# Attention with per-head slopes, residual normalisation and a gated feed-forward stack

A Trainium2 kernel in raw Bass, and a series of changes to it. Each change is traced through the code, then its result is given.

The attention part walks software-pipelined steps t from -4 to 32 or 33 by queue, on the tensor, scalar and vector engines over 16 head positions k each, and handles several of the 32 batches at different stages within one step. The tensor engine computes one set of scores for the row maxima in three rotating PSUM banks (ps_a) and a second set for the exponentials in four (ps_b), while ps_o collects the weighted values. The scalar engine runs the exponentials and most PSUM copies, the vector engine the maxima, residuals and normalisation, Pool the splitting into high and low parts, and the sync queue most of the DMAs. A_USES and B_USES list the users of each bank in order, and take_a and take_b wait for the last live user before the bank is written again. All order between queues comes from semaphore counts, and ffn then takes over the PSUM banks chunk by chunk for the feed-forward layers.

## The inputs

The reference program's inputs, by name, type and shape:

~~~text
L0_attn_x: float32 [32, 256, 128]
L0_attn_wq: float32 [128, 128]
L0_attn_wk: float32 [128, 128]
L0_attn_wv: float32 [128, 128]
L0_attn_wo: float32 [128, 128]
L0_attn_bo: float32 [128]
L0_ffn_w1_w: float32 [512, 128]
L0_ffn_w1_s: float32 [512]
L0_ffn_w2_w: float32 [512, 128]
L0_ffn_w2_s: float32 [512]
L0_ffn_h1_w: float32 [512, 512]
L0_ffn_h1_s: float32 [512]
L0_ffn_h2_w: float32 [512, 512]
L0_ffn_h2_s: float32 [512]
L0_ffn_w3_w: float32 [128, 512]
L0_ffn_w3_s: float32 [128]
~~~

## The kernel

This version passes the check below. Parts that the changes do not touch are left out, as marked.

~~~python
from contextlib import ExitStack
import numpy as np
import concourse.bass as bass
from concourse import mybir
F32 = mybir.dt.float32
F32R = mybir.dt.float32r
BF16 = mybir.dt.bfloat16
ACT = mybir.ActivationFunctionType
ALU = mybir.AluOpType
AX_X = mybir.AxisListType.X
AX_XY = mybir.AxisListType.XY
P = 128
BATCH = 32
SEQ = 256
D = 128
HEADS = 16
DH = D // HEADS
BLK = SEQ // P
HALF = HEADS // 2
GROUP = 4
VCOLS = 32
HID = 512
KT = HID // P
CHUNK = 512
CB = CHUNK // P
CHUNKS = BATCH * SEQ // CHUNK
EPS = 1e-5
RAW_BUFS = 4
N_PIECES = 11
DMA = 16
PARTS = 3
MPARTS = 2
TERMS = 6
STACK = TERMS * DH
GROUPS = 2
TILE = P // GROUPS
HG = HEADS // GROUPS
HH = HG // 2
KA = STACK + 4
MROW = KA
KB = KA + MPARTS
OCOLS = VCOLS // 2
SLOTS = BLK * HEADS
SPILLS = 5
XT_BUFS = 6
def slopes():
    start = 2.0 ** (-2.0 ** (-(np.log2(HEADS) - 3)))
    return [float(np.float32(start * start ** i)) for i in range(HEADS)]
def wait(eng, sem, value):
    if not isinstance(value, int) or value > 0:
        eng.wait_ge(sem, value)
def wait_apart(eng, sem, value, passed):
    wait(eng, sem, value)
    if not isinstance(value, int):
        eng.sem_inc(passed, 1)
AT = {"v": 2, "wo": 2, "pv 3": 4, "max 0": 6, "turn o": 6, "pv 0": 6, "turn norm": 9, "pv 1": 9, "qk": 12, "max 1": 12, "pv 2": 15}
AHEAD = 4
STACKS = 4
A_USES = [use for k in range(HEADS) for use in (k, *(n for n in ("wo", "turn o") if AT[n] == k))]
B_USES = [use for k in range(HEADS) for use in (k, *(n for n in ("v", "max 0", "turn norm", "qk", "max 1") if AT[n] == k))]
A_BANKS, B_BANKS = 3, 4
def packed(h):
    j, g = divmod(h, GROUP)
    return j // 2 * HALF + g * 2 + j % 2
def a_slot(t, k):
    n = k + AHEAD
    return t + 1 + n // HEADS, n % HEADS
def live(index, count):
    return not isinstance(index, int) or 0 <= index < count
def a_bank(t, use):
    return (t * len(A_USES) + A_USES.index(use)) % A_BANKS
def b_bank(t, use):
    return (t * len(B_USES) + B_USES.index(use)) % B_BANKS
def a_batch(t, use):
    return t - {"wo": 2, "turn o": 1}[use] if isinstance(use, str) else a_slot(t, use)[0]
def b_batch(t, use):
    return t + {"v": 0, "max 0": 1, "max 1": 1, "turn norm": -1, "qk": 4}[use] if isinstance(use, str) else t
def last_use(t, use, uses, banks, batch, first):
    at = t * len(uses) + uses.index(use) - banks
    while at >= first * len(uses):
        t, n = divmod(at, len(uses))
        if live(batch(t, uses[n]), BATCH):
            return t, uses[n]
        at -= banks
    return None
def drive(eng, step, first, loop_from, loop_to, last, unroll):
    for t in range(first, loop_from):
        step(t, t % unroll)
    with eng.Fori(0, (loop_to - loop_from) // unroll, 1) as i:
        for u in range(unroll):
            step(i * unroll + (loop_from + u), (loop_from + u) % unroll)
    for t in range(loop_to, last + 1):
        step(t, t % unroll)
class Carried:
    def __init__(self, nc, ctx):
        def sb(name, shape, dt=F32):
            return ctx.enter_context(nc.sbuf_tensor(name, shape, dt))
        def sem(name):
            return ctx.enter_context(nc.semaphore(name))
# ... lines 100 to 116 left out
        self.ps_a = [ctx.enter_context(nc.psum_tensor(f"ps_a{i}", [P, 512], F32)) for i in range(A_BANKS)]
        self.ps_b = [ctx.enter_context(nc.psum_tensor(f"ps_b{i}", [P, 512], F32)) for i in range(B_BANKS)]
        self.ps_o = ctx.enter_context(nc.psum_tensor("ps_o", [P, 512], F32))
# ... lines 120 to 138 left out
def load_chunk(sp, x1_dram, c, dst, signal):
    for n in range(CHUNK // SEQ):
        sp.dma_start(dst[:, n * BLK:(n + 1) * BLK, :],
                     x1_dram.rearrange("(c n) p a d -> c p n a d", n=CHUNK // SEQ)[c, :, n, :, :]).then_inc(signal, DMA)
class Tail:
    pass
def attention(nc, block, wts, x, xT, wqT, wkT, wvT, woT, bo, qscale, ident, eye, corner, rows, x1_dram, qk_dram, raw_w, scales,
              carried):
    slope = slopes()
    with ExitStack() as ctx:
        def sb(name, shape, dt=F32):
            return ctx.enter_context(nc.sbuf_tensor(name, shape, dt))
# ... lines 151 to 212 left out
        FIRST, LAST = -4, BATCH + 1
        X_BANK = next(i for i in range(A_BANKS) if all(
# ... lines 215 to 220 left out
        PIECE_FIRST = 2
        piece_at = range(PIECE_FIRST, PIECE_FIRST + N_PIECES)
        assert len(pieces) == N_PIECES
        def raw_piece(n):
            width = pieces[n][2].shape[2]
            return raw[:, n % RAW_BUFS, :].rearrange("p (k n) -> p k n", n=width)
        N_CONST, N_QK_CONST, N_LATE = 3, 3, 3
        FLAG_AT = PIECE_FIRST + N_PIECES + 2
# ... lines 229 to 233 left out
        def _(sp):
# ... lines 235 to 250 left out
            def stack(b, half):
                src = qk_dram[b % 2].rearrange("n r d (g h j) t -> h g (r d) n (j t)", g=GROUPS, h=2)
                for g in range(GROUPS):
                    dst = qk_stack[b % STACKS][g * TILE:g * TILE + STACK, :, half * HH:(half + 1) * HH, :]
                    sp.dma_start(dst.rearrange("p n j t -> p n (j t)"), src[half, g]).then_inc(stacked[b % 2][half], DMA)
            def max_rows(b, i, hf):
                wait(sp, m_split, b * 2 + hf + 1)
                for r in range(MPARTS):
                    dst = qk_stack[i][MROW + r:P:TILE, 0, hf * HH:(hf + 1) * HH, :]
                    sp.dma_start(dst.rearrange("g h (b q) -> g (h b) q", b=BLK),
                                 mrow[hf][:, r, :]).then_inc(m_landed[hf], DMA)
            def step(t, s):
                par = s % 2
# ... lines 264 to 300 left out
                if t == BATCH:
                    sp.wait_ge(carried.xT_done, 1)
                    load_chunk(sp, x1_dram, 1, carried.x_in, carried.xin_landed)
            for t in range(FIRST, LAST + 1):
                step(t, t % STACKS)
                if t == FIRST + 1:
                    for dst, src in ((wv_sb, wvT), (wo_sb, woT), (bo_sb, bo)):
                        sp.dma_start(dst[:], src).then_inc(late_landed, DMA)
        @block.tensor
        def _(pe):
            def take_a(t, use):
                before = last_use(t, use, A_USES, A_BANKS, a_batch, FIRST)
                if before is not None:
                    b = a_batch(*before)
                    if before[1] == "wo":
                        wait(pe, res_done, b + 1)
                    elif before[1] == "turn o":
                        wait(pe, normed, b + 1)
                    else:
                        wait(pe, max_done, b * HEADS + a_slot(*before)[1] + 1)
                return ps_a[a_bank(t, use)]
            def take_b(t, use):
                before = last_use(t, use, B_USES, B_BANKS, b_batch, FIRST)
                if before is not None:
# ... lines 325 to 331 left out
                    elif isinstance(before[1], str):
                        wait(pe, m_copied, b * 2 + int(before[1][-1]) + 1)
                    else:
                        wait(pe, exp_done, b * HEADS + before[1] + 1)
# ... lines 336 to 352 left out
            def scores(t, s, k):
                b_a, h_a = a_slot(t, k)
                i_a = (s + (1 if k < HEADS - AHEAD else 2)) % STACKS
                in_a, in_b = live(b_a, BATCH), live(t, BATCH)
                if in_a:
                    if h_a % HALF == 0:
                        wait(pe, stacked[b_a % 2][h_a // HALF], (b_a // 2 + 1) * GROUPS * DMA)
                    to_a = take_a(t, k)
                if in_b:
                    if k % HALF == 0:
                        wait(pe, m_landed[k // HALF], (t + 1) * MPARTS * DMA)
                    to_b = take_b(t, k)
                for half in range(BLK):
                    for side in range(2):
                        if in_a:
                            score_max(to_a, i_a, h_a, half, side)
                        if in_b:
                            score_exp(to_b, s, k, half, side)
                for sub in range(2):
                    if in_a:
                        mm_a = add_corner(to_a, h_a % GROUPS, 0, sub)
                    if in_b:
                        mm_b = add_corner(to_b, (k ^ 1) % GROUPS, 1, sub)
                if in_a:
                    mm_a.then_inc(scores_a, 1)
                if in_b:
                    mm_b.then_inc(scores_b, 1)
            def pv(b, par, j):
                if j == 0:
                    wait(pe, v_copied, b + 1)
                    wait(pe, o_copied, b)
                wait(pe, exp_done, b * HEADS + GROUP * (j + 1))
                pack, side = divmod(j, 2)
                v_flat = v_aug[par].rearrange("p b h c -> p b (h c)")
                for kb in range(BLK):
                    for g in range(GROUP):
                        h = j * GROUP + g
                        first = packed(h) * VCOLS - side * OCOLS
                        mm = pe.matmul(ps_o[VCOLS * g:VCOLS * (g + 1), pack, :],
                                       v_flat[:, kb, first:first + VCOLS], probs[:, h % HALF, kb * SEQ:(kb + 1) * SEQ],
                                       start=(side == 0 and kb == 0), stop=(side == 1 and kb == BLK - 1),
                                       skip_group_check=True)
                mm.then_inc(pv_done, 1)
            def turn_max(t, hf):
                wait(pe, max_done, (t + 1) * HEADS + (hf + 1) * HALF)
                ps = take_b(t, f"max {hf}")
                if t < 0:
                    pe.wait_ge(neg_set, 1)
                pe.transpose(ps[:, 0:P], neg_sb[:, hf, :], id_sb[:]).then_inc(mT_done, 1)
            def project_v(t):
                wait(pe, xT_landed, (t + 1) * DMA)
                ps = take_b(t, "v")
                for tb in range(BLK):
                    mm = pe.matmul(ps[:, tb * D:(tb + 1) * D], xT_sb[t % XT_BUFS][:, tb * P:(tb + 1) * P],
                                   wv_sb[:], start=True, stop=True, skip_group_check=True)
                mm.then_inc(v_done, 1)
            def project_out(t):
                wait(pe, oT_copied, t - 1)
                ps = take_a(t, "wo")
                for qb in range(BLK):
                    mm = pe.matmul(ps[:, qb * D:(qb + 1) * D], oT_sb[:, qb * P:(qb + 1) * P], wo_sb[:],
                                   start=True, stop=True, skip_group_check=True)
                mm.then_inc(wo_done, 1)
                if t == FLAG_AT:
                    pe.wait_ge(ones_set, 1)
                    pe.wait_ge(lo_marked, 1)
                    pe.matmul(ps[0:VCOLS, SEQ:SEQ + N_PIECES], ones[:], has_lo[:], start=True, stop=True,
                              skip_group_check=True).then_inc(lo_counted, 1)
            def turn_o(t):
                wait(pe, o_copied, t)
                ps = take_a(t, "turn o")
                for qb in range(BLK):
                    for j in range(2):
                        mm = pe.transpose(ps[:, (qb * 2 + j) * P:(qb * 2 + j + 1) * P],
                                          o_sb[:, j, qb * P:(qb + 1) * P], id_sb[:])
                mm.then_inc(o_turned, 1)
            def turn_norm(t):
                wait(pe, normed, t)
                ps = take_b(t, "turn norm")
                for qb in range(BLK):
                    mm = pe.transpose(ps[:, qb * P:(qb + 1) * P], o_norm[:, qb, :], id_sb[:])
                mm.then_inc(oT_done, 1)
            def project_qk(t):
                wait(pe, xT_landed, (t + 5) * DMA)
                if t == FIRST:
                    pe.wait_ge(wq_scaled, 1)
                ps = take_b(t, "qk")
                for n, w in enumerate((wqs_sb, wk_sb)):
                    mm = pe.matmul(ps[:, n * SEQ:(n + 1) * SEQ], w[:], xT_sb[(t + 4) % XT_BUFS][:], start=True, stop=True,
                                   skip_group_check=True)
                mm.then_inc(qk_done, 1)
            def step(t, s):
                par = s % 2
                if t == FIRST + 2:
                    pe.wait_ge(const_landed, N_CONST * DMA)
                    pe.wait_ge(const_set, 2)
                if t == 0:
                    pe.wait_ge(late_landed, N_LATE * DMA)
                if t == BATCH:
                    pe.wait_ge(carried.xin_landed, CHUNK // SEQ * DMA)
                    pe.wait_ge(max_done, BATCH * HEADS)
                    for a in range(CB):
                        mm = pe.transpose(ps_a[X_BANK][:, a * P:(a + 1) * P], carried.x_in[:, a, :], id_sb[:])
                    mm.then_inc(carried.xT_done, 1)
                for k in range(HEADS):
                    scores(t, s, k)
                    if k == AT["v"] and live(t, BATCH):
                        project_v(t)
                    if k == AT["wo"] and live(t - 2, BATCH):
                        project_out(t)
                    if k == (3 if t < 0 else AT["max 0"]) and live(t + 1, BATCH):
                        turn_max(t, 0)
                    if k == AT["turn o"] and live(t - 1, BATCH - 1):
                        turn_o(t)
                    if k == AT["turn norm"] and live(t - 1, BATCH - 1):
                        turn_norm(t)
                    if k == AT["qk"] and live(t + 4, BATCH):
                        project_qk(t)
                    if k == AT["max 1"] and live(t + 1, BATCH):
                        turn_max(t, 1)
                    if k == AT["pv 3"] and live(t - 1, BATCH):
                        pv(t - 1, 1 - par, 3)
                    for j in range(3):
                        if k == AT[f"pv {j}"] and live(t, BATCH):
                            pv(t, par, j)
            for t in range(FIRST, BATCH + 1):
                step(t, t % STACKS)
            tail.turn_o, tail.turn_norm, tail.project_out = turn_o, turn_norm, project_out
        @block.scalar
        def _(act):
            def copy_max(t, hf):
                wait(act, mT_done, (t + 1) * 2 + hf + 1)
                wait(act, m_split, t * 2 + hf + 1)
                nc.scalar.activation(max_f[hf][:], ps_b[b_bank(t, f"max {hf}")][0:BLK * HALF, 0:P],
                                     ACT.Copy).then_inc(m_copied, 1)
            def copy_oT(t):
                wait(act, oT_done, t)
                wait(act, wo_done, t - 1)
                nc.scalar.activation(oT_sb[:], ps_b[b_bank(t, "turn norm")][:, 0:SEQ], ACT.Copy).then_inc(oT_copied, 1)
            def lay_rows(i, n):
                nc.scalar.activation(qk_stack[i][:, n, :, :], rows_sb[:, n, :].unsqueeze(1).broadcast_to([P, HG, SEQ]),
                                     ACT.Copy).then_inc(rows_laid[i], 1)
            def step(t, s):
                par = s % 2
                if t == BATCH:
                    act.wait_ge(carried.xT_done, 1)
                    nc.scalar.activation(carried.x_parts[:, 0, :], ps_a[X_BANK][:], ACT.Copy).then_inc(carried.x_hi, 1)
                for k in range(HEADS):
                    if live(t, BATCH):
                        h = k ^ 1
                        wait(act, scores_b, t * HEADS + k + 1)
                        if k % GROUP == 0:
                            wait(act, pv_done, t * 4 + k // GROUP - 1)
                        nc.scalar.activation(probs[:, h % HALF, :], ps_b[b_bank(t, k)][:], ACT.Exp,
                                             scale=slope[h]).then_inc(exp_done, 1)
                    if k == 2 and live(t, BATCH):
                        wait(act, v_done, t + 1)
                        wait(act, pv_done, (t - 1) * 4)
                        if t < 2:
                            act.wait_ge(v_laid, 4)
                        nc.scalar.activation(v_aug[par][:, :, :, 0:DH],
                                             ps_b[b_bank(t, "v")][:, 0:BLK * D].rearrange("p (a h d) -> p a h d", a=BLK, d=DH),
                                             ACT.Copy).then_inc(v_copied, 1)
                    if k == 3 and live(t - 1, BATCH):
                        wait(act, pv_done, t * 4)
                        wait(act, o_turned, t - 1)
                        nc.scalar.activation(o_sb[:], ps_o[:], ACT.Copy).then_inc(o_copied, 1)
                    if k == 6 and live(t + 1, BATCH):
                        copy_max(t, 0)
                    if k == 9 and live(t - 1, BATCH - 1):
                        copy_oT(t)
                    if k == 12 and live(t + 4, BATCH):
                        wait(act, qk_done, t + 5)
                        wait(act, qk_left, t + 4)
                        nc.scalar.activation(qk_f[:], ps_b[b_bank(t, "qk")][:].rearrange("p (n t) -> p n t", n=2),
                                             ACT.Copy).then_inc(qk_copied, 1)
                    if k == 12 and live(t + 1, BATCH):
                        copy_max(t, 1)
                    if t < FIRST + 3 and k == 12:
                        act.wait_ge(rows_landed, DMA)
                        lay_rows(t - FIRST, 1)
                        if t == FIRST + 2:
                            for i, n in ((2, 0), (3, 0), (3, 1)):
                                lay_rows(i, n)
            for dst, src in ((wq_sb, wqT), (qscale_sb, qscale)):
                act.dma_start(dst[:], src).then_inc(qk_const_landed, DMA)
            for dst, src in ((eye_f, eye), (corner_f, corner), (id_sb, ident)):
                act.dma_start(dst[:], src).then_inc(const_landed, DMA)
            for t in range(FIRST, BATCH + 1):
                step(t, t % STACKS)
            tail.copy_oT = copy_oT
        @block.vector
        def _(dve):
            def lay_rows(i):
                nc.vector.tensor_copy(qk_stack[i][:, 0, :, :], rows_sb[:, 0, :].unsqueeze(1).broadcast_to([P, HG, SEQ])
                                      ).then_inc(rows_laid[i], 1)
# ... lines 549 to 552 left out
            def add_residual(t, par):
                wait(dve, wo_done, t - 1)
                wait(dve, xb_done, t - 1)
                wait(dve, x1_done, t - 3)
                nc.vector.tensor_tensor(res[par][:].rearrange("p a d -> p (a d)"), ps_a[a_bank(t, "wo")][:, 0:BLK * D],
                                        xb_sb[par][:].rearrange("p a d -> p (a d)"), ALU.add).then_inc(res_done, 1)
            def take_stats(t, par):
                wait(dve, res_done, t - 1)
                for a in range(BLK):
                    nc.vector.bn_stats(bn6[:, a, :], res[par][:, a, :]).then_inc(bn_done, 1)
            def sum_stats(t, par):
                wait(dve, bn_done, (t - 1) * BLK)
                for a in range(BLK):
                    nc.vector.bn_aggr(meanvar[par][:, a, :], bn6[:, a, :]).then_inc(stats_done, 1)
# ... lines 567 to 576 left out
            def normalise(t):
                b = t - 1
                packs = ps_a[a_bank(t, "turn o")][:].rearrange("p (i c) -> p i c", c=OCOLS)
                wait(dve, o_turned, b + 1)
                nc.vector.reciprocal(recip[:], packs[:, :, DH]).then_inc(recip_done, 1)
                wait(dve, oT_done, b)
                wait(dve, recip_done, b + 1)
                nc.vector.tensor_tensor(o_norm[:].rearrange("p a (h d) -> p (a h) d", d=DH), packs[:, :, 0:DH],
                                        recip[:].unsqueeze(2).broadcast_to([P, SLOTS, DH]),
                                        ALU.mult).then_inc(normed, 1)
            def step(t, s):
                par = s % 2
                if t == BATCH:
                    dve.wait_ge(carried.x_hi, 1)
                    nc.vector.tensor_tensor(carried.x_parts[:, 1, :], ps_a[X_BANK][:], carried.x_parts[:, 0, :].bitcast(F32),
                                            ALU.subtract).then_inc(carried.x_lo, 1)
                for k in range(HEADS):
                    b_a, h_a = a_slot(t, k)
                    if live(b_a, BATCH):
                        if h_a % HALF == 0:
                            wait(dve, mT_done, b_a * 2 + h_a // HALF - 1)
                        wait(dve, scores_a, b_a * HEADS + h_a + 1)
                        nc.vector.tensor_reduce(negmax[:, h_a // HALF, h_a % GROUPS, h_a % HALF // GROUPS, :],
                                                ps_a[a_bank(t, k)][:].rearrange("p (b k) -> p b k", b=BLK),
                                                AX_X, ALU.max, negate=True).then_inc(max_done, 1)
                    if k == 2 and live(t - 2, BATCH):
                        if t == FLAG_AT:
                            dve.wait_ge(lo_counted, 1)
                            nc.vector.tensor_reduce(carried.flag[:], ps_a[a_bank(t, "wo")][0:1, SEQ:SEQ + N_PIECES], AX_X,
                                                    ALU.max).then_inc(carried.flag_set, 1)
                        add_residual(t, par)
                    if k == 4 and live(t - 2, BATCH):
                        take_stats(t, par)
                    if k == 5 and live(t - 2, BATCH):
                        sum_stats(t, par)
                    if k == 6 and live(t - 1, BATCH):
                        normalise(t)
                    if t == FLAG_AT - 1 and k == 12:
                        dve.wait_ge(lo_seen, N_PIECES)
                        nc.vector.tensor_scalar(has_lo[:], lo_max[:], 0.0, None, ALU.not_equal).then_inc(lo_marked, 1)
                    if t - 1 in piece_at and k == 12:
                        n = t - 1 - PIECE_FIRST
                        dve.wait_ge(raw_split, n + 1)
                        nc.vector.tensor_reduce(lo_max[:, n:n + 1], pieces[n][1].bitcast(F32), AX_XY, ALU.max,
                                                apply_absolute_value=True).then_inc(lo_seen, 1)
# ... lines 622 to 632 left out
        def _(pool):
            for i in range(2):
                nc.gpsimd.memset(v_aug[i][:, :, :, DH + 1:VCOLS], 0.0).then_inc(v_laid, 1)
                nc.gpsimd.memset(v_aug[i][:, :, :, DH:DH + 1], 1.0).then_inc(v_laid, 1)
            nc.gpsimd.memset(carried.minus_half[:], -0.5).then_inc(carried.eps_done, 1)
            nc.gpsimd.memset(ones[:], 1.0).then_inc(ones_set, 1)
            nc.gpsimd.memset(neg_sb[:, :, BLK * HALF:P], 0.0).then_inc(neg_set, 1)
            bo_b = bo_sb[:].unsqueeze(1).broadcast_to([P, BLK, D])
            def load_piece(n):
                if n >= RAW_BUFS:
                    pool.wait_ge(raw_split, n - RAW_BUFS + 1)
                nc.gpsimd.dma_start(raw_piece(n), pieces[n][2]).then_inc(raw_landed[n % RAW_BUFS], DMA)
            def split_piece(n):
                hi, lo, _ = pieces[n]
                pool.wait_ge(raw_landed[n % RAW_BUFS], (n // RAW_BUFS + 1) * DMA)
                nc.gpsimd.tensor_copy(hi, raw_piece(n)).then_inc(raw_hi, 1)
                pool.wait_ge(raw_hi, n + 1)
                nc.gpsimd.tensor_tensor(lo, raw_piece(n), hi.bitcast(F32), ALU.subtract).then_inc(raw_split, 1)
            def split_max(b, hf):
                wait(pool, m_copied, b * 2 + hf + 1)
                wait(pool, m_landed[hf], b * MPARTS * DMA)
                nc.gpsimd.tensor_copy(mrow[hf][:, 0, :], max_f[hf][:]).then_inc(m_first, 1)
                wait(pool, m_first, b * 2 + hf + 1)
                nc.gpsimd.tensor_tensor(mrow[hf][:, 1, :], max_f[hf][:], mrow[hf][:, 0, :], ALU.subtract).then_inc(m_split, 1)
            def split_qk(b, parts):
                wait(pool, qk_copied, b + 1)
                wait(pool, qk_split, b)
                wait(pool, spilled, (b - 1) * SPILLS * DMA)
                nc.gpsimd.tensor_copy(parts[:, 0, :, :], qk_f[:]).then_inc(qk_first, 1)
                wait(pool, qk_first, b + 1)
                nc.gpsimd.tensor_tensor(qk_rest[:], qk_f[:], parts[:, 0, :, :], ALU.subtract).then_inc(qk_left, 1)
                wait(pool, qk_left, b + 1)
                nc.gpsimd.tensor_copy(parts[:, 1, :, :], qk_rest[:]).then_inc(qk_second, 1)
                wait(pool, qk_second, b + 1)
                nc.gpsimd.tensor_tensor(parts[:, 2, :, :], qk_rest[:], parts[:, 1, :, :], ALU.subtract).then_inc(qk_split, 1)
            def step(t, s):
                par = s % 2
                if t + 1 in piece_at:
                    load_piece(t + 1 - PIECE_FIRST)
                if live(t, BATCH):
                    split_max(t, 1)
                if t == -1:
                    split_max(0, 0)
                if live(t + 3, BATCH) and t + 3 > 0:
                    split_qk(t + 3, qk_sb[1 - par])
                if live(t + 1, BATCH) and t >= 0:
                    split_max(t + 1, 0)
                if live(t - 1, BATCH):
                    if t == 1:
                        pool.wait_ge(late_landed, N_LATE * DMA)
                    wait(pool, x_landed, t * DMA)
                    wait(pool, res_done, t - 3)
                    nc.gpsimd.tensor_tensor(xb_sb[1 - par][:], x_sb[1 - par][:], bo_b, ALU.add).then_inc(xb_done, 1)
                if live(t - 2, BATCH - 1):
                    norm_x1(nc, pool, t - 2, par, carried)
                if t in piece_at:
                    split_piece(t - PIECE_FIRST)
            for t in range(FIRST, LAST + 1):
                step(t, t % STACKS)
    return tail
def ffn(nc, block, wts, x1_dram, out, carried, tail):
    (w1h, w1l), (w2h, w2l), (h1h, h1l), (h2h, h2l), (w3h, w3l) = wts
    with ExitStack() as ctx:
        def sb(name, shape, dt=F32):
            return ctx.enter_context(nc.sbuf_tensor(name, shape, dt))
# ... lines 698 to 711 left out
        y_out = sb("y_out", [P, CB, D])
        ps_r, ps_s, ps_x, ps_y = tail.ps_r, tail.ps_s, tail.ps_x, tail.ps_y
        passed = {e: sem(f"passed2_{e}") for e in ("sp", "dve", "pool")}
        xres_landed, out_stored = sem("xres_landed"), sem("out_stored")
        silu_in, up_in, silu_done, gate_done = sem("silu_in"), sem("up_in"), sem("silu_done"), sem("gate_done")
        g1_hi, g1_lo = sem("g1_hi"), sem("g1_lo")
        l2_done, gelu2_done, g2_lo = sem("l2_done"), sem("gelu2_done"), sem("g2_lo")
        l3_done, gelu3_done, g3_lo = sem("l3_done"), sem("gelu3_done"), sem("g3_lo")
        l4_done, y_copied, y_turned = sem("l4_done"), sem("y_copied"), sem("y_turned")
        res_done, bn_done, stats_done = sem("res2_done"), sem("bn2_done"), sem("stats2_done")
        eps_done, rstd_done, out_done = sem("eps2_done"), sem("rstd2_done"), sem("out_done")
        STEPS = dict(first=-1, loop_from=3, loop_to=CHUNKS - 3, last=CHUNKS, unroll=1)
        def tokens(dram, c):
            return dram[c].rearrange("a p d -> p a d")
        out_c = out.rearrange("(c n) (a p) d -> c p n a d", n=CHUNK // SEQ, p=P)
        NB = CHUNK // SEQ
        @block.sync
        def _(sp):
            def step(c, s):
                if live(c - 1, CHUNKS):
                    wait_apart(sp, res_done, c - 1, passed["sp"])
                    load_chunk(sp, x1_dram, c - 1, x_res, xres_landed)
                if live(c - 2, CHUNKS):
                    wait_apart(sp, out_done, c - 1, passed["sp"])
                    for n in range(NB):
                        sp.dma_start(out_c[c - 2, :, n, :, :], y_out[:, n * BLK:(n + 1) * BLK, :]).then_inc(out_stored, DMA)
                if live(c + 3, CHUNKS):
                    wait_apart(sp, xT_done, c + 3, passed["sp"])
                    load_chunk(sp, x1_dram, c + 3, x_in, xin_landed)
                if isinstance(c, int) and c == 0:
                    sp.wait_ge(carried.x1_done, BATCH)
                    sp.dma_start(x1_dram[BATCH - 1], carried.x1_sb[(BATCH - 1) % 2][:]).then_inc(carried.x1_stored, DMA)
                if isinstance(c, int) and c == 1:
                    sp.wait_ge(carried.x1_stored, BATCH * DMA)
            drive(sp, step, **STEPS)
            sp.wait_ge(out_done, CHUNKS)
            for n in range(NB):
                sp.dma_start(out_c[CHUNKS - 1, :, n, :, :], y_out[:, n * BLK:(n + 1) * BLK, :]).then_inc(out_stored, DMA)
            sp.wait_ge(out_stored, CHUNKS * NB * DMA)
        @block.tensor
        def _(pe):
            def product_part(ps, o, wh, wl, ah, al, kt, k):
                w_hi = wh[:, k, o * P:(o + 1) * P]
                a_hi, a_lo = (ah[:, k, :], al[:, k, :]) if kt > 1 else (ah, al)
                pe.matmul(ps[:], w_hi, a_hi, start=(k == 0), stop=False)
                if wl is not None:
                    pe.matmul(ps[:], wl[:, k, o * P:(o + 1) * P], a_hi, start=False, stop=False)
                return pe.matmul(ps[:], w_hi, a_lo, start=False, stop=(k == kt - 1))
            def product(ps, o, wh, wl, ah, al, kt, ready=None):
                for k in range(kt):
                    if ready is not None:
                        ready(k)
                    mm = product_part(ps, o, wh, wl, ah, al, kt, k)
                return mm
            def step(c, s, lows):
                if isinstance(c, int) and c == 0:
                    wait(pe, gate_done, KT)
                    for k in range(KT):
                        wait(pe, g1_lo, k + 1)
                        for o in range(KT):
                            mm = product_part(ps_r[o], o, h1h, lows["h1"], g1h, g1l, KT, k)
                            if k == KT - 1:
                                mm.then_inc(l2_done, 1)
                elif live(c, CHUNKS):
                    for o in range(KT):
                        wait(pe, gelu3_done, (c - 1) * KT + o + 1)
                        ready = (lambda k: wait(pe, g1_lo, c * KT + k + 1)) if o == 0 else None
                        product(ps_r[o], o, h1h, lows["h1"], g1h, g1l, KT, ready).then_inc(l2_done, 1)
                if live(c - 1, CHUNKS):
                    if isinstance(c, int) and c == 1:
                        pe.wait_ge(tail.res_done, BATCH)
                    wait(pe, res_done, c - 1)
                    product(ps_y, 0, w3h, lows["w3"], g3h, g3l, KT,
                            lambda k: wait(pe, g3_lo, (c - 1) * KT + k + 1)).then_inc(l4_done, 1)
                if live(c + 1, CHUNKS):
                    wait(pe, x_lo, c + 2)
                    first = isinstance(c, int) and c == -1
                    if first:
                        pe.wait_ge(tail.o_copied, BATCH)
                        pe.wait_ge(tail.exp_done, BATCH * HEADS)
                    for o in range(KT):
                        if first and o == KT - 1:
                            pe.wait_ge(tail.oT_copied, BATCH)
                        wait(pe, silu_done, (c + 1) * KT + o - 1)
                        product(ps_s[o % 2], o, w1h, lows["w1"], xh, xl, 1).then_inc(silu_in, 1)
                        if live(c, CHUNKS):
                            wait(pe, gelu2_done, c * KT + o + 1)
                        product(ps_r[o], o, w2h, lows["w2"], xh, xl, 1).then_inc(up_in, 1)
                        if first and o == 0:
                            tail.turn_o(BATCH)
# ... lines 802 to 805 left out
                if live(c + 2, CHUNKS):
                    wait(pe, xin_landed, (c + 3) * NB * DMA)
                    wait(pe, x_lo, c + 2)
                    if isinstance(c, int) and c == -1:
                        pe.wait_ge(tail.normed, BATCH)
                    for a in range(CB):
                        mm = pe.transpose(ps_x[:, a * P:(a + 1) * P], x_in[:, a, :], id_sb[:])
                    mm.then_inc(xT_done, 1)
                if live(c - 1, CHUNKS):
                    wait(pe, y_copied, c)
                    for a in range(CB):
                        mm = pe.transpose(ps_y[:, a * P:(a + 1) * P], y_sb[:, a * P:(a + 1) * P], id_sb[:])
                    mm.then_inc(y_turned, 1)
                if live(c, CHUNKS):
                    for o in range(KT):
                        if live(c + 1, CHUNKS):
                            wait(pe, gate_done, (c + 1) * KT + o + 1)
                        else:
                            wait(pe, gelu2_done, c * KT + o + 1)
                        ready = (lambda k: wait(pe, g2_lo, c * KT + k + 1)) if o == 0 else None
                        product(ps_r[o], o, h2h, lows["h2"], g2h, g2l, KT, ready).then_inc(l3_done, 1)
            pe.wait_ge(carried.flag_set, 1)
            any_lo = pe.value_load(carried.flag[:].bitcast(mybir.dt.int32))
# ... lines 829 to 834 left out
        def _(act):
            def gelus(c, layer, in_done, out_hi, prev_use, prev_lo, done):
                for o in range(KT):
                    wait(act, in_done, c * KT + o + 1)
                    wait(act, prev_lo[0], prev_lo[1] + o + 1)
                    if o == 0 and prev_use is not None:
                        wait(act, *prev_use)
                    if layer == 0 and o == 0 and isinstance(c, int) and c == 0:
                        act.wait_ge(carried.stats_done, BATCH * BLK)
                    scale = sc[:, 2 + layer, o:o + 1]
                    nc.scalar.activation(gelu_f[:, o, :], ps_r[o][:], ACT.Gelu, scale=scale)
                    nc.scalar.activation(out_hi[:, o, :], ps_r[o][:], ACT.Gelu, scale=scale).then_inc(done, 1)
            def step(c, s):
                if live(c, CHUNKS):
                    gelus(c, 0, l2_done, g2h, (l3_done, c * KT), (g3_lo, (c - 1) * KT), gelu2_done)
                for o in range(KT):
                    if live(c + 1, CHUNKS):
                        wait(act, silu_in, (c + 1) * KT + o + 1)
                        wait(act, gate_done, c * KT + o + 1)
                        nc.scalar.activation(act_f[:, o, :], ps_s[o % 2][:], ACT.Silu,
                                             scale=sc[:, 0, o:o + 1]).then_inc(silu_done, 1)
                    if o == 1 and isinstance(c, int) and c == -1:
                        tail.copy_oT(BATCH)
                    if o == 1 and live(c - 1, CHUNKS):
                        wait(act, l4_done, c)
                        wait(act, y_turned, c - 1)
                        nc.scalar.activation(y_sb[:], ps_y[:], ACT.Copy, scale=sc3[:, 0:1]).then_inc(y_copied, 1)
                if isinstance(c, int) and c == -1:
                    for o in range(KT):
                        act.wait_ge(gate_done, o + 1)
                        nc.scalar.activation(g1h[:, o, :], gate_f[:, o, :], ACT.Copy).then_inc(g1_hi, 1)
                if live(c + 2, CHUNKS):
                    wait(act, xT_done, c + 3)
                    wait(act, up_in, (c + 2) * KT)
                    nc.scalar.activation(xh, ps_x[:], ACT.Copy).then_inc(x_hi, 1)
                if live(c, CHUNKS):
                    gelus(c, 1, l3_done, g3h, (l4_done, c), (g2_lo, c * KT), gelu3_done)
            act.wait_ge(carried.scales_landed, 5 * DMA)
            drive(act, step, **STEPS)
        @block.vector
        def _(dve):
            def lows(c, hi, lo, done, signal):
                for o in range(KT):
                    wait(dve, done, c * KT + o + 1)
                    nc.vector.tensor_tensor(lo[:, o, :], gelu_f[:, o, :], hi[:, o, :].bitcast(F32),
                                            ALU.subtract).then_inc(signal, 1)
            def normalise(c):
                wait(dve, rstd_done, c + 1)
                wait(dve, out_stored, c * NB * DMA)
                wait_apart(dve, stats_done, (c + 1) * CB, passed["dve"])
                for a in range(CB):
                    ins = nc.vector.tensor_scalar(y_out[:, a, :], res[:, a, :], meanvar[:, a, 0:1],
                                                  rstd[:, a:a + 1], ALU.subtract, ALU.mult)
                ins.then_inc(out_done, 1)
# ... lines 889 to 940 left out
        def _(pool):
            norm_x1(nc, pool, BATCH - 1, (BATCH - 1) % 2, carried)
            def step(c, s):
                if live(c - 1, CHUNKS):
                    wait(pool, out_done, c - 1)
                    wait_apart(pool, stats_done, c * CB, passed["pool"])
                    nc.gpsimd.tensor_scalar(vareps[:], meanvar[:, :, 1], EPS, None, ALU.add).then_inc(eps_done, 1)
                    wait(pool, eps_done, c)
                    nc.gpsimd.tensor_tensor(rstd[:], vareps[:], minus_half[:], ALU.pow).then_inc(rstd_done, 1)
            drive(pool, step, **STEPS)
def build(nc, a, out):
    x1_dram = nc.dram_tensor("x1_scratch", [BATCH, P, BLK, D], F32, kind="Internal").ap()
    qk_dram = nc.dram_tensor("qk_scratch", [2, 2, TERMS, DH, HEADS, SEQ], BF16, kind="Internal").ap()
    with ExitStack() as ctx:
        wts = []
        for name, kt, n in (("w1", 1, HID), ("w2", 1, HID), ("h1", KT, HID), ("h2", KT, HID), ("w3", KT, D)):
            wts.append(tuple(ctx.enter_context(nc.sbuf_tensor(f"{name}_{part}", [P, kt, n], F32R)) for part in ("hi", "lo")))
# ... lines 958 to 978 left out
def shape_constants():
# ... lines 980 to 984 left out
    qscale = np.tile(1.0 / (np.array(slopes()).reshape(HG, GROUPS).T.reshape(-1) * np.sqrt(float(DH))), DH).astype(np.float32)
    return {
        "qscale": np.broadcast_to(qscale, (P, D)),
        "ident": np.eye(P, dtype=np.float32),
        "eye": np.tile(np.eye(TILE, dtype=np.float32), (GROUPS, 1)),
# ... lines 990 to 992 left out
def by_slot(w):
    order = sorted(range(HEADS), key=packed)
    return w.T.reshape(D, HEADS, DH)[:, order].reshape(D, D)
def by_feature(w):
    return w.reshape(HG, GROUPS, DH, D).transpose(2, 1, 0, 3).reshape(D, D).T
def kernel(**inputs):
# ... lines 999 to 1012 left out
    for name, value in laid.items():
        value = np.ascontiguousarray(value)
        arrays[f"in_{name}"] = value
        operands[name] = nc.dram_tensor(f"in_{name}", value.shape, mybir.dt.from_np(value.dtype), kind="ExternalInput").ap()
    out = nc.dram_tensor("out_0", (BATCH, SEQ, D), F32, kind="ExternalOutput").ap()
# ... lines 1018 to 1021 left out
~~~

## The check

Each version is built for the chip and then run in the instruction-level simulator with its race detector on. The run must end, and the outputs must be finite and agree with the reference within bounds. A version can fail by a data race (a PSUM bank conflict among them), a semaphore race, a deadlock, NaN or inf, wrong values, a read of memory that it has not written, or a refusal by the build. The simulator fills memory that was never written with NaN and refuses most reads of bytes that still belong to an earlier tile.

## Change 1, to the kernel above

~~~diff
--- before.py
+++ after.py
@@ -715,7 +715,7 @@
         xres_landed, out_stored = sem("xres_landed"), sem("out_stored")
         silu_in, up_in, silu_done, gate_done = sem("silu_in"), sem("up_in"), sem("silu_done"), sem("gate_done")
         g1_hi, g1_lo = sem("g1_hi"), sem("g1_lo")
-        l2_done, gelu2_done, g2_lo = sem("l2_done"), sem("gelu2_done"), sem("g2_lo")
+        l2_done, gelu2_done, g2_hi, g2_lo = sem("l2_done"), sem("gelu2_done"), sem("g2_hi"), sem("g2_lo")
         l3_done, gelu3_done, g3_lo = sem("l3_done"), sem("gelu3_done"), sem("g3_lo")
         l4_done, y_copied, y_turned = sem("l4_done"), sem("y_copied"), sem("y_turned")
         res_done, bn_done, stats_done = sem("res2_done"), sem("bn2_done"), sem("stats2_done")
@@ -744,8 +744,8 @@
                 if isinstance(c, int) and c == 1:
                     sp.wait_ge(carried.x1_stored, BATCH * DMA)
             drive(sp, step, **STEPS)
-            sp.wait_ge(out_done, CHUNKS)
             for n in range(NB):
+                sp.wait_ge(out_done, CHUNKS + n)
                 sp.dma_start(out_c[CHUNKS - 1, :, n, :, :], y_out[:, n * BLK:(n + 1) * BLK, :]).then_inc(out_stored, DMA)
             sp.wait_ge(out_stored, CHUNKS * NB * DMA)
         @block.tensor
@@ -763,15 +763,24 @@
                         ready(k)
                     mm = product_part(ps, o, wh, wl, ah, al, kt, k)
                 return mm
+            def turn_x(c):
+                wait(pe, xin_landed, (c + 3) * NB * DMA)
+                wait(pe, x_lo, c + 2)
+                if isinstance(c, int) and c == -1:
+                    pe.wait_ge(tail.normed, BATCH)
+                for a in range(CB):
+                    mm = pe.transpose(ps_x[:, a * P:(a + 1) * P], x_in[:, a, :], id_sb[:])
+                mm.then_inc(xT_done, 1)
             def step(c, s, lows):
                 if isinstance(c, int) and c == 0:
-                    wait(pe, gate_done, KT)
-                    for k in range(KT):
-                        wait(pe, g1_lo, k + 1)
-                        for o in range(KT):
-                            mm = product_part(ps_r[o], o, h1h, lows["h1"], g1h, g1l, KT, k)
-                            if k == KT - 1:
-                                mm.then_inc(l2_done, 1)
+                    for pair in range(0, KT, 2):
+                        wait(pe, gate_done, pair + 2)
+                        for k in range(KT):
+                            wait(pe, g1_lo, k + 1)
+                            for o in (pair, pair + 1):
+                                mm = product_part(ps_r[o], o, h1h, lows["h1"], g1h, g1l, KT, k)
+                                if k == KT - 1:
+                                    mm.then_inc(l2_done, 1)
                 elif live(c, CHUNKS):
                     for o in range(KT):
                         wait(pe, gelu3_done, (c - 1) * KT + o + 1)
@@ -787,9 +796,10 @@
                     wait(pe, x_lo, c + 2)
                     first = isinstance(c, int) and c == -1
                     if first:
-                        pe.wait_ge(tail.o_copied, BATCH)
                         pe.wait_ge(tail.exp_done, BATCH * HEADS)
                     for o in range(KT):
+                        if first and o == 1:
+                            pe.wait_ge(tail.o_copied, BATCH)
                         if first and o == KT - 1:
                             pe.wait_ge(tail.oT_copied, BATCH)
                         wait(pe, silu_done, (c + 1) * KT + o - 1)
~~~

The last chunk's stores get one out_done wait each, the c == 0 h1 products run by pairs of ps_r banks, the tail.o_copied wait moves to o == 1, and g2_hi and turn_x are added without uses. Two things are to be checked: whether out_done reaches CHUNKS + 1, and whether the o == 0 products write no bank that the tail.o_copied wait protects.

CHUNKS is 32 * 256 / 512 = 16. normalise raises out_done once per chunk, `ins.then_inc(out_done, 1)` behind its CB loop, and the store of chunk c - 2 accordingly waits for c - 1. The count ends at 16. The new line asks for 16 at n == 0 and 17 at n == 1, so the second store would never be issued. That fault lies behind all 16 chunks.

ps_a, ps_b and ps_o fill the eight PSUM banks. ffn's ps_r[0..3], ps_s[0..1], ps_x and ps_y are eight again, so ps_o returns under one of these names. o_copied counts the scalar engine's read of ps_o. tail.turn_o(BATCH) closes o == 0 with the same wait, so what the line before the loop alone guarded is ps_s[0] and ps_r[0]: there ps_o is taken over.

The waits left are x_lo and exp_done at 512, reached with step 31. The 32nd read of ps_o is issued in step 32 at k == 3. Nothing orders it before the first w1h product, and this bank race comes long before the 17.

Verdict: it fails with a data race.

Result: the version failed with a data race.

~~~text
PsumBankConflict: PSUM bank conflict (core 0): Activation READ(ps_o) and the earlier PE WRITE(ps_o) both use PSUM bank 7, partitions 0-31, and nothing orders them: the earlier instruction is PE instruction #7614 and engine Activation is only synchronized with PE instructions through #7613. Two engines may not access one 2048-byte PSUM bank within the same 32-partition quadrant at the same time, reads included and whether or not their bytes overlap (here partitions 0-127 on PE and 0-127 on Activation): the bank is one single-ported RAM per partition and the hardware does not arbitrate. On trn2 the NEFF runs to completion and NRT reports TRAINIUM_NC_ERROR_TYPE_PSUM_COLLISION (NRT_EXEC_COMPLETED_WITH_ERR, code 1004), a colliding read can return corrupted data and a colliding Activation or DVE write is mostly dropped; measured for every pairing of a PE write, an Activation read or write and a DVE read or write in one block, clean across quadrants and across banks. Order the two with a semaphore wait, or put them on different banks. (neuron-cc's scheduler fences such pairs, in a pass concourse does not run; Tile serializes the accesses to each PSUM bank.)
[cut]
~~~

## Change 2, to the kernel above

~~~diff
--- before.py
+++ after.py
@@ -517,7 +517,7 @@
                         wait(act, pv_done, t * 4)
                         wait(act, o_turned, t - 1)
                         nc.scalar.activation(o_sb[:], ps_o[:], ACT.Copy).then_inc(o_copied, 1)
-                    if k == 6 and live(t + 1, BATCH):
+                    if k == 3 and live(t + 1, BATCH):
                         copy_max(t, 0)
                     if k == 9 and live(t - 1, BATCH - 1):
                         copy_oT(t)
~~~

The scalar engine's copy_max(t, 0) moves from k == 6 to k == 3, while the tensor engine's turn_max(t, 0) keeps its place. Two things are to be checked: whether the tensor engine reaches turn_max(t, 0) with no exp_done count beyond that of k == 3, and whether the m_split count that copy_max(t, 0) awaits comes from Pool work that does not depend on this copy.

B_USES has 21 entries, and take_b looks four positions back. On the scalar queue exps 0 to 3, the v copy and the o_sb copy stand ahead of copy_max(t, 0). For t >= 0 the tensor engine reaches turn_max(t, 0) through uses 4, 5 and 6 at positions 5, 6 and 7, which follow uses 1, 2 and "v". "max 0" is position 8 and follows use 3: exp_done at t * 16 + 4, the exp of k == 3 itself. pv(t - 1, 3) at k == 4, which the o_sb copy awaits, needs only t * 16. At t == -1 no exp is live and turn_max stands at k == 3. No later exp is needed.

copy_max(t, 0) waits for m_split at 2t + 1. split_max(t, 0) supplies it in Pool's step t - 1, after m_copied at 2t + 1 from copy_max(t - 1, 0). In front of it stand split_max(t - 1, 1), needing m_copied 2t, and split_qk(t + 2, ...), needing qk_copied t + 3; both counts come from scalar step t - 2. This copy itself raises m_copied to 2t + 3, which none of them awaits.

Verdict: it passes the check.

Result: the version passed the check.

## Change 3, to the kernel above

This one passes the check and is taken as given; a later change starts from it.

~~~diff
--- before.py
+++ after.py
@@ -309,6 +309,9 @@
         @block.tensor
         def _(pe):
             def take_a(t, use):
+                if (t, use) == (BATCH + 1, "wo"):
+                    wait(pe, res_done, BATCH - 1)
+                    return ps_a[a_bank(t, use)]
                 before = last_use(t, use, A_USES, A_BANKS, a_batch, FIRST)
                 if before is not None:
                     b = a_batch(*before)
~~~

## Change 4, on top of change 3

~~~diff
--- before.py
+++ after.py
@@ -520,11 +520,11 @@
                         wait(act, pv_done, t * 4)
                         wait(act, o_turned, t - 1)
                         nc.scalar.activation(o_sb[:], ps_o[:], ACT.Copy).then_inc(o_copied, 1)
-                    if k == 6 and live(t + 1, BATCH):
+                    if k == 3 and live(t + 1, BATCH):
                         copy_max(t, 0)
                     if k == 9 and live(t - 1, BATCH - 1):
                         copy_oT(t)
-                    if k == 12 and live(t + 4, BATCH):
+                    if k == 13 and live(t + 4, BATCH):
                         wait(act, qk_done, t + 5)
                         wait(act, qk_left, t + 4)
                         nc.scalar.activation(qk_f[:], ps_b[b_bank(t, "qk")][:].rearrange("p (n t) -> p n t", n=2),
~~~

The scalar engine's copy_max(t, 0) moves from k == 6 to k == 3, and its copy into qk_f moves from k == 12 to k == 13, behind copy_max(t, 1). Two things are to be checked: whether the tensor engine reaches turn_max(t, 0) without any exp after k == 3, and whether no work ahead of the qk_f copy needs qk_copied from it.

take_b looks four positions back in B_USES. With copy_max(t, 0) at k == 3, exps 0 to 3, the v copy and the o_sb copy, whose pv(t - 1, 3) needs exp_done t * 16, are issued ahead of it. turn_max(t, 0) takes position 8 and needs position 4, use 3: exp_done t * 16 + 4. The scores in front of it, uses 4 to 6, follow uses 1, 2 and "v". At t == -1 turn_max runs at k == 3 with no exp live. The tensor engine arrives without any later exp.

Ahead of the qk_f copy now stand copy_max(t, 1), the warm-up lay_rows, which wait for rows_landed, and exp 13. copy_max(t, 1) needs mT_done 2t + 4; turn_max(t, 1) at position 17 follows use 10, and project_qk(t) before it follows "turn norm", which copy_oT reads at k == 9. It also needs m_split 2t + 2 from split_max(t, 1), behind at most a load_piece in Pool's step t; the step before asks for qk_copied t + 3. Scores 13, position 18, follow use 11. This copy gives count t + 5, and its bank passes to use 15, position 20, behind scores 13. None of the work ahead needs it.

Verdict: it passes the check.

Result: the version passed the check.

## Change 5, on top of change 2

~~~diff
--- before.py
+++ after.py
@@ -53,7 +53,7 @@
     wait(eng, sem, value)
     if not isinstance(value, int):
         eng.sem_inc(passed, 1)
-AT = {"v": 2, "wo": 2, "pv 3": 4, "max 0": 6, "turn o": 6, "pv 0": 6, "turn norm": 9, "pv 1": 9, "qk": 12, "max 1": 12, "pv 2": 15}
+AT = {"v": 1, "wo": 1, "pv 3": 4, "max 0": 6, "turn o": 6, "pv 0": 6, "turn norm": 8, "pv 1": 10, "qk": 13, "max 1": 13, "pv 2": 15}
 AHEAD = 4
 STACKS = 4
 A_USES = [use for k in range(HEADS) for use in (k, *(n for n in ("wo", "turn o") if AT[n] == k))]
@@ -456,10 +456,10 @@
                     mm.then_inc(carried.xT_done, 1)
                 for k in range(HEADS):
                     scores(t, s, k)
+                    if k == AT["wo"] and live(t - 2, BATCH):
+                        project_out(t)
                     if k == AT["v"] and live(t, BATCH):
                         project_v(t)
-                    if k == AT["wo"] and live(t - 2, BATCH):
-                        project_out(t)
                     if k == (3 if t < 0 else AT["max 0"]) and live(t + 1, BATCH):
                         turn_max(t, 0)
                     if k == AT["turn o"] and live(t - 1, BATCH - 1):
@@ -521,14 +521,14 @@
                         copy_max(t, 0)
                     if k == 9 and live(t - 1, BATCH - 1):
                         copy_oT(t)
-                    if k == 12 and live(t + 4, BATCH):
+                    if k == 13 and live(t + 4, BATCH):
                         wait(act, qk_done, t + 5)
                         wait(act, qk_left, t + 4)
                         nc.scalar.activation(qk_f[:], ps_b[b_bank(t, "qk")][:].rearrange("p (n t) -> p n t", n=2),
                                              ACT.Copy).then_inc(qk_copied, 1)
-                    if k == 12 and live(t + 1, BATCH):
+                    if k == 14 and live(t + 1, BATCH):
                         copy_max(t, 1)
-                    if t < FIRST + 3 and k == 12:
+                    if t < FIRST + 3 and k == 14:
                         act.wait_ge(rows_landed, DMA)
                         lay_rows(t - FIRST, 1)
                         if t == FIRST + 2:
@@ -599,7 +599,7 @@
                         nc.vector.tensor_reduce(negmax[:, h_a // HALF, h_a % GROUPS, h_a % HALF // GROUPS, :],
                                                 ps_a[a_bank(t, k)][:].rearrange("p (b k) -> p b k", b=BLK),
                                                 AX_X, ALU.max, negate=True).then_inc(max_done, 1)
-                    if k == 2 and live(t - 2, BATCH):
+                    if k == 1 and live(t - 2, BATCH):
                         if t == FLAG_AT:
                             dve.wait_ge(lo_counted, 1)
                             nc.vector.tensor_reduce(carried.flag[:], ps_a[a_bank(t, "wo")][0:1, SEQ:SEQ + N_PIECES], AX_X,
@@ -607,7 +607,7 @@
                         add_residual(t, par)
                     if k == 4 and live(t - 2, BATCH):
                         take_stats(t, par)
-                    if k == 5 and live(t - 2, BATCH):
+                    if k == 11 and live(t - 2, BATCH):
                         sum_stats(t, par)
                     if k == 6 and live(t - 1, BATCH):
                         normalise(t)
~~~

The AT positions of several projections and transposes change, project_out goes ahead of project_v, and the matching scalar and vector steps move, sum_stats to k == 11. Two things are to be checked: whether the banks now given to "wo" and "turn o" stay apart from X_BANK, tail.ps_x and tail.ps_y while in use, and whether each take_b wait is met by scalar work issued earlier.

A_USES has 18 entries. "wo" now has index 2 and "turn o" index 8, and 18 is a multiple of A_BANKS, so a_bank gives 2 for both at every t. Within the steps take_a waits for normed or res_done between them. In ffn the first transposes into ps_x, at c == -1, wait for xin_landed, x_lo and `pe.wait_ge(tail.normed, BATCH)`. normed counts the vector engine's read of the "turn o" bank, so ps_x is ps_a[2].

The steps run project_out 31 times. The 32nd, tail.project_out for BATCH + 1, writes ps_a[2] as well, after normed 32. add_residual(BATCH + 1) reads it behind wo_done 32, xb_done 32 and x1_done 30. In the ffn lines shown, tail.res_done is awaited only at c == 1, for ps_y. The transposes therefore write bank 2 with nothing ordering them against that read, the collision that the Trainium skill's PSUM page describes.

The take_b place holds: "max 0" at position 8 follows use 3, "qk" at 17 use 10 and "max 1" at 18 use 11, all exps issued before the copies at k == 3, 13 and 14.

Verdict: it fails with a data race.

Result: the version failed with a data race.

~~~text
PsumBankConflict: PSUM bank conflict (core 0): DVE READ(ps_a2) and the earlier PE WRITE(ps_a2) both use PSUM bank 2, partitions 0-31, and nothing orders them: the earlier instruction is PE instruction #7641 and engine DVE is only synchronized with PE instructions through #7637. Two engines may not access one 2048-byte PSUM bank within the same 32-partition quadrant at the same time, reads included and whether or not their bytes overlap (here partitions 0-127 on PE and 0-127 on DVE): the bank is one single-ported RAM per partition and the hardware does not arbitrate. On trn2 the NEFF runs to completion and NRT reports TRAINIUM_NC_ERROR_TYPE_PSUM_COLLISION (NRT_EXEC_COMPLETED_WITH_ERR, code 1004), a colliding read can return corrupted data and a colliding Activation or DVE write is mostly dropped; measured for every pairing of a PE write, an Activation read or write and a DVE read or write in one block, clean across quadrants and across banks. Order the two with a semaphore wait, or put them on different banks. (neuron-cc's scheduler fences such pairs, in a pass concourse does not run; Tile serializes the accesses to each PSUM bank.)
[cut]
~~~

## Change 6, on top of change 4

~~~diff
--- before.py
+++ after.py
@@ -457,19 +457,21 @@
                     for a in range(CB):
                         mm = pe.transpose(ps_a[X_BANK][:, a * P:(a + 1) * P], carried.x_in[:, a, :], id_sb[:])
                     mm.then_inc(carried.xT_done, 1)
+                if t == FIRST + 2:
+                    project_qk(t)
                 for k in range(HEADS):
                     scores(t, s, k)
+                    if k == AT["wo"] and live(t - 2, BATCH):
+                        project_out(t)
                     if k == AT["v"] and live(t, BATCH):
                         project_v(t)
-                    if k == AT["wo"] and live(t - 2, BATCH):
-                        project_out(t)
-                    if k == (3 if t < 0 else AT["max 0"]) and live(t + 1, BATCH):
+                    if k == (5 if t < 0 else AT["max 0"]) and live(t + 1, BATCH):
                         turn_max(t, 0)
                     if k == AT["turn o"] and live(t - 1, BATCH - 1):
                         turn_o(t)
                     if k == AT["turn norm"] and live(t - 1, BATCH - 1):
                         turn_norm(t)
-                    if k == AT["qk"] and live(t + 4, BATCH):
+                    if k == (8 if t < 0 else AT["qk"]) and live(t + 4, BATCH) and t != FIRST + 2:
                         project_qk(t)
                     if k == AT["max 1"] and live(t + 1, BATCH):
                         turn_max(t, 1)
@@ -522,6 +524,9 @@
                         nc.scalar.activation(o_sb[:], ps_o[:], ACT.Copy).then_inc(o_copied, 1)
                     if k == 3 and live(t + 1, BATCH):
                         copy_max(t, 0)
+                        if t == -1:
+                            lay_rows(3, 0)
+                            lay_rows(3, 1)
                     if k == 9 and live(t - 1, BATCH - 1):
                         copy_oT(t)
                     if k == 13 and live(t + 4, BATCH):
~~~

During warm-up, project_qk and turn_max(t, 0) move, project_out goes ahead of project_v, and lay_rows(3, 0) and lay_rows(3, 1) are also issued at t == -1. Two things are to be checked: whether those added writes to qk_stack[3] are ordered before every DMA into it, and whether project_qk(FIRST + 2) finds its bank free and its waits satisfiable before that step's scores.

The added lay_rows stand at t == -1, k == 3 of the scalar queue. stack fills qk_stack[b % STACKS], so slot 3 first takes batch 3. project_qk(-1) computes that batch at k == 8, the scalar engine copies it at k == 13, and split_qk(3, ...) waits for qk_copied 4. Its DMAs come behind the added writes.

project_qk(FIRST + 2) takes position 16 of t == -2, bank (-42 + 16) % 4 = 2. The two projections before it took banks 0 and 1, last_use finds no live user, and xT_landed at 48 needs no scores of that step.

What decides is a third place. At t == FIRST + 2, k == 12, `for i, n in ((2, 0), (3, 0), (3, 1)):` remains, so lay_rows(3, 0) writes qk_stack[3] twice. Between the two, the scalar engine waits for qk_done 3, qk_left 2 and mT_done 1; the last rests on batch 0, in qk_stack[0]. None covers the first write, so the writes race. Both copy the same rows_sb row, so for these two writes a chip would hold equal bytes, and only the detector's rule is broken.

Verdict: it fails with a data race.

Result: the version failed with a data race.

~~~text
RaceCondition: Single-core race (core 0)
WRITE(qk_stack3) without proper synchronization with prior op WRITE(qk_stack3) which is Activation instruction #12, but this WRITE is only synchronized with Activation instructions through #9.
Prior Instruction I-10463 : ACT Activation out=[dt.bfloat16@qk_stack3_set:[[4096, 128], [1, 2048]]] in=[dt.float32@x_in_set:[[512, 128], [0, 8], [1, 256]], 0, 1, 0] func=ActivationFunctionType.Copy  update:S[rows_laid3]++1
Current Instruction I-10470 : ACT Activation out=[dt.bfloat16@qk_stack3_set:[[4096, 128], [1, 2048]]] in=[dt.float32@x_in_set:[[512, 128], [0, 8], [1, 256]], 0, 1, 0] func=ActivationFunctionType.Copy  update:S[rows_laid3]++1
~~~
